# A change to a kernel

A Trainium2 kernel in raw Bass. Each change is traced through the code before it is run; then its result is given, and at the end why.

## The inputs

From the reference program:

~~~python
kernel_name = 'mk_decoder_preln_d2_seqx_r4_00baa5'
~~~

The reference program's inputs, by name, type and shape:

~~~text
x: float32 [2, 1024, 256]
ctx_768: float32 [2, 154, 192]
L0_attn_w_q: float32 [16, 16]
L0_attn_b_q: float32 [16, 16]
L0_attn_phi_q: float32 [16, 16]
L0_attn_w_k: float32 [16, 16]
L0_attn_b_k: float32 [16, 16]
L0_attn_phi_k: float32 [16, 16]
L0_attn_w_v: float32 [16, 16]
L0_attn_b_v: float32 [16, 16]
L0_attn_w_out: float32 [256]
L0_attn_b_out: float32 [256]
L0_xattn_ln1_g: float32 [256]
L0_xattn_ln1_b: float32 [256]
L0_xattn_ln2_g: float32 [192]
L0_xattn_ln2_b: float32 [192]
L0_xattn_Wq: float32 [256, 256]
L0_xattn_bq: float32 [256]
L0_xattn_Wk: float32 [192, 256]
L0_xattn_bk: float32 [256]
L0_xattn_Wv: float32 [192, 256]
L0_xattn_bv: float32 [256]
L0_xattn_Wo: float32 [256, 256]
L0_xattn_bo: float32 [256]
L0_ffn_gate_weight: float32 [8, 256]
L0_ffn_e_score_correction_bias: float32 [8]
L0_ffn_gate_proj: float32 [8, 128, 256]
L0_ffn_up_proj: float32 [8, 128, 256]
L0_ffn_down_proj: float32 [8, 256, 128]
L1_attn_q_w: float32 [256, 256]
L1_attn_q_b: float32 [256]
L1_attn_k_w: float32 [256, 256]
L1_attn_k_b: float32 [256]
L1_attn_v_w: float32 [256, 512]
L1_attn_v_b: float32 [512]
L1_attn_g_w: float32 [256, 512]
L1_attn_g_b: float32 [512]
L1_attn_o_w: float32 [512, 256]
L1_attn_o_b: float32 [256]
L1_xattn_Wq: float32 [256, 512]
L1_xattn_Wk: float32 [192, 512]
L1_xattn_Wv: float32 [192, 512]
L1_xattn_Wo: float32 [512, 256]
L1_xattn_bo: float32 [256]
L1_ffn_k0: bool [512, 1024]
L1_ffn_k1: bool [1024, 1024]
L1_ffn_k2: bool [1024, 256]
L1_ffn_s0: float32 []
L1_ffn_s1: float32 []
L1_ffn_s2: float32 []
~~~

## The kernel

This version passes the check below. Parts that the changes do not touch are left out, as marked.

~~~python
from contextlib import ExitStack
import itertools
import math
import numpy as np
import concourse.bass as bass
from concourse import mybir
from concourse.alu_op_type import AluOpType as ALU
ACT = mybir.ActivationFunctionType
F32 = mybir.dt.float32
F16 = mybir.dt.float16
BF16 = mybir.dt.bfloat16
U8 = mybir.dt.uint8
U32 = mybir.dt.uint32
AX_X = mybir.AxisListType.X
P = 128
B, S, D = 2, 1024, 256
NT = B * S // P
# ... lines 18 to 43 left out
        self.eng, self.sem, self.base, self.seen = eng, sem, 0, 0
# ... lines 45 to 51 left out
        self.before = self.base + self.seen
# ... lines 53 to 56 left out
def wait(eng, sem, n):
    if not (isinstance(n, int) and n <= 0):
        eng.wait_ge(sem, n)
QUADS, SLOTS, EXPS = 8, 9, 12
RING = 24
ROOT2 = math.sqrt(2.0)
QUADS, SLOTS, EXPS = 8, 9, 12
RING = 24
ROOT2 = math.sqrt(2.0)
QUADS, SLOTS, EXPS = 8, 9, 12
RING = 24
ROOT2 = math.sqrt(2.0)
PER_RADIAN = TABLE / (2 * math.pi)
QUADS, SLOTS, EXPS = 8, 9, 12
RING = 24
ROOT2 = math.sqrt(2.0)
PER_RADIAN = TABLE / (2 * math.pi)
QUADS, SLOTS, EXPS = 8, 9, 12
RING = 24
ROOT2 = math.sqrt(2.0)
PER_RADIAN = TABLE / (2 * math.pi)
def table_attention(nc, x, ins, early):
    with ExitStack() as ctx:
        sb = lambda n, s, d=F32: ctx.enter_context(nc.sbuf_tensor(f"t_{n}", s, d))
        signals = ctx.enter_context(Signals(nc))
        sem = lambda n: signals.new(f"t_{n}")
        ps = lambda n, s, d=F32: ctx.enter_context(nc.psum_tensor(f"t_{n}", s, d))
        ident = sb("ident", [P, P])
# ... lines 85 to 93 left out
        pT = sb("pT", [P, RING, 512])
# ... lines 95 to 129 left out
        GROUPS = QUADS // 2
# ... lines 131 to 217 left out
        def _(v):
# ... lines 219 to 226 left out
            def variances(b):
# ... lines 228 to 230 left out
                s0, s1, s2, s3 = (sm[:, k, tiles] for k in range(4))
# ... lines 232 to 235 left out
                v.scalar_tensor_tensor(s3, s1, 1.0 / D, s0, ALU.mult, ALU.add).then_inc(var_ready, 1)
# ... lines 237 to 243 left out
            def normalise(t0, t1, done):
                for t in range(t0, t1):
                    v.tensor_scalar(xn[:, t], x[:, t, :], sm[:, 2, t:t + 1], sm[:, 4, t:t + 1],
                                    ALU.subtract, ALU.mult).then_inc(done, 1)
# ... lines 248 to 328 left out
            def copy_o(g, j):
                v.wait_ge(weighed, SLOTS * g + LAST_SLOT[j] + 1)
# ... lines 331 to 346 left out
            def pre_o(n):
                t0, tiles, c0, wide = place_of(n)
# ... lines 349 to 356 left out
            def post_o(n):
                t0, tiles, c0, wide = place_of(n)
# ... lines 359 to 455 left out
        def _(a):
# ... lines 457 to 493 left out
            def copy_o(g, j):
                a.wait_ge(weighed, SLOTS * g + LAST_SLOT[j] + 1)
                if g:
                    a.wait_ge(ot_turned, 2 * (g - 1) + j + 1)
                a.copy(oT[:, j, :], ot[j][:]).then_inc(ot_copied, 1)
# ... lines 499 to 507 left out
            for h in range(2):
# ... lines 509 to 514 left out
                for c, (w, parts) in enumerate(((cosines, cos_parts), (sines, sin_parts))):
                    a.wait_ge(formed, 2 * h + 1 + c)
                    a.copy(parts[:, :, 0, 512 * h:512 * h + 512], piece(w)).then_inc(rounded, 1)
# ... lines 518 to 634 left out
CTX, CK = 154, 192
# ... lines 636 to 639 left out
class Rows:
    RING = 4
    def __init__(self, nc, ctx, signals, name, x, room):
        sb = lambda n, s, d=F32: ctx.enter_context(nc.sbuf_tensor(f"{name}_{n}", s, d))
        sem = lambda n: signals.new(f"{name}_{n}")
# ... lines 645 to 696 left out
    def high(self, a, n):
        if n % 2 == 0:
            a.wait_ge(self.nm_ready, n // 2 + 1)
        for t in (2 * n, 2 * n + 1):
            wait(a, self.turned, t - self.RING + 1)
            a.activation(self.xh[:, t % self.RING, 0, :], self.x[:, t, :], ACT.Identity, bias=self.sm[:, 0, t:t + 1], scale=self.sm[:, 3, t:t + 1]).then_inc(self.xh_ready, 1)
    def low(self, v, own, n):
# ... lines 704 to 706 left out
        for t in (2 * n, 2 * n + 1):
            v.wait_ge(own.sem, own.base + own.seen - 1 + t % 2)
            v.wait_ge(self.xh_ready, t + 1)
            wait(v, self.turned, t - self.RING + 1)
            v.tensor_tensor(self.xh[:, t % self.RING, 1, :], self.xn[:, t % 2, :], self.xh[:, t % self.RING, 0, :], ALU.subtract).then_inc(self.xn_ready, 1)
# ... lines 712 to 717 left out
    def copy(self, a, t, d):
        a.wait_ge(self.turned, t + 1)
        a.copy(self.tile(t), d.rearrange("p (c k) -> p c k", c=4)).then_inc(self.xT_ready, 1)
QSCALE = (512 // 8) ** -0.5 / WGAIN
class Opening:
    SPANS, FIRST = ((0, 4), (4, 10), (10, NT)), 2
    def __init__(self, signals, x, room):
        sem = lambda n: signals.new(f"op_{n}")
# ... lines 726 to 729 left out
        self.ident = room[:, 1280:1280 + P]
        self.qT = room[:, 1408:2432].rearrange("p (t c k) -> p t c k", t=2, c=4)
# ... lines 732 to 762 left out
    def normalise(self, a, t):
        a.wait_ge(self.nm_ready, 1 + sum(t >= n for n, _ in self.SPANS[1:]))
        wait(a, self.x_turned, t - 1)
        a.activation(self.xn[:, t % 2, :], self.x[:, t, :], ACT.Identity, bias=self.sm[:, 0, t:t + 1], scale=self.sm[:, 3, t:t + 1]).then_inc(self.normed, 1)
# ... lines 767 to 774 left out
    def high(self, a, t, ps):
        a.wait_ge(self.x_turned, t + 1)
        a.copy(self.xT[:, t % 2, 0:2, :], ps[:, 0:D].rearrange("p (c k) -> p c k", c=2)).then_inc(self.x_high, 1)
# ... lines 778 to 780 left out
    def project(self, t_, t, keys, psq):
        if t >= self.FIRST:
            t_.wait_ge(self.q_copied, t)
        t_.wait_ge(self.x_split, t + 1)
        for ec in range(4):
            for c in range(2):
                for px, pw in ((0, 0), (0, 1), (1, 0)):
                    last = t_.matmul(psq[:, P * ec:P * ec + P], keys.wq16[:, pw, c, P * ec:P * ec + P], self.xT[:, t % 2, 2 * px + c, :],
                                     start=(ec + c + px + pw == 0), stop=(c + px == 2), skip_group_check=True)
        last.then_inc(self.q_ready, 1)
    def copy_q(self, a, t, psq):
        a.wait_ge(self.q_ready, t + 1)
        a.mul(self.qT[:, t % 2].rearrange("p c k -> p (c k)"), psq[:], QSCALE).then_inc(self.q_copied, 1)
class Early:
    def __init__(self, nc, ctx, signals):
        sb = lambda n, s, d=F32: ctx.enter_context(nc.sbuf_tensor(f"ce_{n}", s, d))
# ... lines 797 to 822 left out
class Keys:
    NH, SLOTS = 8, 10
# ... lines 825 to 829 left out
        sb = lambda n, s, d=F32: ctx.enter_context(nc.sbuf_tensor(f"ck_{n}", s, d))
        sem = lambda n: signals.new(f"ck_{n}")
        self.kT = sb("kT", [P, 4, B * CTX])
# ... lines 833 to 852 left out
        self.ident = ahead.ident
        self.cT, self.ps = cT, psum
# ... lines 855 to 902 left out
        ps = self.ps[:, i % 2, :]
# ... lines 904 to 920 left out
    def step_high(self, a, i):
        kind, c = self.STEPS[i]
        a.wait_ge(self.prod, i + 1)
        if kind == "k":
            a.mul(self.kT[:, c, :], self.ps[:, i % 2, 0:B * CTX], 1.0 / WGAIN).then_inc(self.k_used, 1)
# ... lines 926 to 934 left out
    def step_product(self, t_, i):
        mm = t_.matmul
        kind, c = self.STEPS[i]
        ps = self.ps[:, i % 2, :]
# ... lines 939 to 971 left out
def single_attention(nc, x, ins, lent, keys, ahead, early, routes):
    SCALE = E1 ** -0.5
    PAIRS, RINGS = NT // 2, 4
    SPANS = ((0, 4), (4, 10), (10, NT))
    CHUNKS = ((0, P), (P, P), (2 * P, B * CTX - 2 * P))
    LO = Keys.LO_ROW
    THREE = ((0, 0), (0, 1), (1, 0))
    with ExitStack() as ctx:
        sb = lambda n, s, d=F32: ctx.enter_context(nc.sbuf_tensor(f"c0_{n}", s, d))
        signals = ctx.enter_context(Signals(nc))
        sem = lambda n: signals.new(f"c0_{n}")
        ps = lambda n, s, d=F32: ctx.enter_context(nc.psum_tensor(f"c0_{n}", s, d))
# ... lines 984 to 998 left out
        mx, rec = sb("mx", [P, 2, 2]), sb("rec", [P, 2, 2, 2])
        pn = sb("pn", [P, 2, 2, 2, P])
        pT = sb("pT", [P, 2, 2, 4, P], F16)
# ... lines 1002 to 1004 left out
        psx, pss, pst, pso, extra = ps("psx", [P, 512]), ps("pss", [P, 2, 512]), ps("pst", [P, 512]), ps("pso", [P, 512]), ps("extra", [P, 512])
        keys.borrow(ahead, early.cT, ps("keys", [P, 2, 512]))
        ident = keys.ident
# ... lines 1008 to 1018 left out
        scored, max_ready, exp_done, rec_ready, p_turned, p_high, p_split = (
            sem(n) for n in ("scored", "max_ready", "exp_done", "rec_ready", "p_turned", "p_high", "p_split"))
        out_ready, x_done = sem("out_ready"), sem("x_done")
# ... lines 1022 to 1032 left out
        def inside(p):
            return 0 <= p < PAIRS
        def two(a):
            return a.rearrange("p (b k) -> p b k", b=B)
        def tokens(k):
            c0, n = CHUNKS[k]
# ... lines 1039 to 1056 left out
        def _(g):
# ... lines 1058 to 1073 left out
            g.memset(pn[:, :, :, 1, :], 0.0).then_inc(made, 1)
# ... lines 1075 to 1087 left out
        def _(v):
# ... lines 1089 to 1129 left out
            def x_low(p):
                if inside(p):
                    v.wait_ge(x_high, p + 1)
                    v.tensor_tensor(xT[:, p % RINGS, 2:4, :], psx[:].rearrange("p (c k) -> p c k", c=2), xT[:, p % RINGS, 0:2, :], ALU.subtract).then_inc(x_split, 1)
            def maxima(p):
                if inside(p):
                    v.wait_ge(scored, p + 1)
                    wait(v, exp_done, p - 1)
                    v.tensor_reduce(mx[:, p % 2, :], two(pss[:, p % 2, 0:2 * CTX]), AX_X, ALU.max, negate=True).then_inc(max_ready, 1)
            def shares(p):
                if inside(p):
                    q = p % 2
                    v.wait_ge(exp_done, p + 1)
# ... lines 1143 to 1145 left out
            def p_low(p):
                if inside(p):
                    q = p % 2
                    v.wait_ge(p_high, p + 1)
                    v.tensor_tensor(pT[:, q, 1].rearrange("p s k -> p (s k)"), pst[:], pT[:, q, 0].rearrange("p s k -> p (s k)"), ALU.subtract).then_inc(p_split, 1)
            def add(p):
                if inside(p):
                    v.wait_ge(out_ready, p + 1)
                    v.wait_ge(rec_ready, p + 1)
                    for i in range(2):
                        t = 2 * p + i
                        last = v.scalar_tensor_tensor(x[:, t, :], pso[:, D * i:D * i + D], rec[:, p % 2, 1, i:i + 1], x[:, t, :], ALU.mult, ALU.add)
                    last.then_inc(x_done, 1)
            def woven(s):
                if s in WEIGH_OUT:
                    vo_low(WEIGH_OUT.index(s))
# ... lines 1162 to 1189 left out
            x_low(0)
# ... lines 1191 to 1204 left out
            v.scalar_tensor_tensor(row[r], extra[r, 0:B * CTX], SCALE, row_high[r], ALU.mult, ALU.subtract).then_inc(row_ready, 1)
            offsets(1)
            x_low(1)
            keys.low_of(v, 2)
            keys.low_of(v, 3)
            for s in STEPS:
# ... lines 1211 to 1213 left out
                p_low(s - 1)
                maxima(s + 1)
                if s >= 0:
                    x_low(s + 2)
# ... lines 1218 to 1243 left out
        def _(a):
# ... lines 1245 to 1247 left out
            def normalise(p):
                if inside(p):
                    a.wait_ge(nm_ready, 1 + sum(2 * p >= t0 for t0, _ in SPANS[1:]))
                    wait(a, x_turned, p - 1)
                    for t in (2 * p, 2 * p + 1):
                        a.activation(xn[:, t % 4, :], x[:, t, :], ACT.Identity, bias=sm[:, 0, t:t + 1], scale=sm[:, 3, t:t + 1]).then_inc(normed, 1)
            def high_x(p):
                if inside(p):
                    a.wait_ge(x_turned, p + 1)
                    wait(a, scored, p - RINGS + 1)
                    a.copy(xT[:, p % RINGS, 0:2, :], psx[:].rearrange("p (c k) -> p c k", c=2)).then_inc(x_high, 1)
# ... lines 1259 to 1264 left out
            def exps(p):
                if inside(p):
                    q = p % 2
                    a.wait_ge(max_ready, p + 1)
                    a.wait_ge(made, 6)
                    wait(a, p_turned, p - 1)
                    wait(a, rec_ready, p - 1)
                    for i in range(2):
                        flat = pn[:, q, i].rearrange("p s k -> p (s k)")
                        last = a.activation(flat[:, 0:CTX], pss[:, q, CTX * i:CTX * i + CTX], ACT.Exp, bias=mx[:, q, i:i + 1], scale=1.0, accum_out=flat[:, CTX:CTX + 1])
                    last.then_inc(exp_done, 1)
            def high_p(p):
                if inside(p):
                    a.wait_ge(p_turned, p + 1)
                    wait(a, out_ready, p - 1)
                    a.copy(pT[:, p % 2, 0].rearrange("p s k -> p (s k)"), pst[:]).then_inc(p_high, 1)
            def woven(s):
                if s in WEIGH_OUT:
                    b = WEIGH_OUT.index(s)
# ... lines 1284 to 1290 left out
            normalise(0)
# ... lines 1292 to 1296 left out
            normalise(1)
# ... lines 1298 to 1305 left out
            a.copy(c16[:, 0, 0, :], full[:, 0, :]).then_inc(c_high, 1)
# ... lines 1307 to 1319 left out
            a.mul(row_high[r], extra[r, 0:B * CTX], SCALE).then_inc(row_hi, 1)
            a.mul(row[0:1], extra[0:1, 0:B * CTX], SCALE).then_inc(row_hi, 1)
            high_x(1)
            normalise(2)
# ... lines 1324 to 1326 left out
            for s in STEPS:
                woven(s)
                exps(s + 1)
# ... lines 1330 to 1332 left out
                high_p(s)
                high_x(s + 3)
                normalise(s + 4)
# ... lines 1336 to 1346 left out
                if s in (7, 8):
                    for t in (2 * s - 14, 2 * s - 13):
                        routes.copy(a, t, TURNED[t % 2])
# ... lines 1350 to 1352 left out
        def _(t_):
            mm = t_.matmul
            def parted(d, pairs):
                todo = [(l[:, pl], r[:, pr]) for l, r in pairs for pl, pr in THREE]
                for n, (l, r) in enumerate(todo):
                    last = mm(d, l, r, start=(n == 0), stop=(n == len(todo) - 1))
                return last
            def turn_x(p):
                if inside(p):
                    t_.wait_ge(normed, 2 * p + 2)
                    wait(t_, x_split, p)
                    for c in range(2):
                        for i in range(2):
                            last = t_.transpose(psx[:, 2 * P * c + P * i:2 * P * c + P * i + P], xn[:, (2 * p + i) % 4, P * c:P * c + P], ident[:])
                    last.then_inc(x_turned, 1)
            def project(n):
                w = wk16 if n < 2 else wv16
                c = n % 2
                if n == 0:
                    t_.wait_ge(c_split, 2)
                    t_.wait_ge(in_split, 4)
                    t_.wait_ge(c_mid, 1)
                    t_.wait_ge(c_ends, 2)
                if n >= 2:
                    t_.wait_ge(in_split, 4)
                    t_.wait_ge(a_split, n - 1)
                parted(KV_BANK[n], [(w[0:r, :, ch, P * c:P * c + P], c16[0:r, :, ch, :]) for ch, r in ((0, P), (1, CK - P))]).then_inc(kv_made, 1)
            def score(p):
                if inside(p):
                    b, q, r = p // (PAIRS // B), p % 2, p % RINGS
                    t_.wait_ge(x_split, p + 1)
                    wait(t_, exp_done, p - 1)
                    for i in range(2):
                        d = pss[:, q, CTX * i:CTX * i + CTX]
                        for c in range(2):
                            for px, pw in THREE:
                                mm(d, xT[:, r, 2 * px + c, P * i:P * i + P], A[:, pw, c, b, :], start=(i + c + px + pw == 0), stop=False, skip_group_check=True)
                        last = mm(d, one16[:], row[:, CTX * b:CTX * b + CTX], start=False, stop=True, skip_group_check=True)
                    last.then_inc(scored, 1)
            def turn_p(p):
                if inside(p):
                    t_.wait_ge(exp_done, p + 1)
                    wait(t_, p_split, p)
                    if p == 0:
                        t_.wait_ge(kv_split, 3)
                    for k in range(4):
                        last = t_.transpose(pst[:, P * k:P * k + P], pn[:, p % 2, k // 2, k % 2, :], ident[:])
                    last.then_inc(p_turned, 1)
            def output(p):
                if inside(p):
                    b, q = p // (PAIRS // B), p % 2
                    t_.wait_ge(p_split, p + 1)
                    wait(t_, x_done, p)
                    if p % (PAIRS // B) == 0:
                        t_.wait_ge(vo_split, b + 1)
                    for i in range(2):
                        for k in range(2):
                            for pa, pw in THREE:
                                last = mm(pso[:, D * i:D * i + D], pT[:, q, pa, 2 * i + k, :], VO[:, pw, b, k, :],
                                          start=(i + k + pa + pw == 0), stop=(k + pa == 2), skip_group_check=True)
                    last.then_inc(out_ready, 1)
            def woven(s):
                if s in WEIGH_OUT:
                    weigh_out(WEIGH_OUT.index(s))
                for i in WOVEN.get(s, ()):
                    keys.step_product(t_, i)
            def weigh_out(b):
# ... lines 1420 to 1428 left out
                for n, (ec, (pv, pw)) in enumerate((ec, pp) for ec in range(2) for pp in THREE):
                    mm(d[:, 0:D], v16[:, pv, ec, CTX * b:CTX * b + P], wo16[:, pw, ec, :], start=(n == 0), stop=(n == 5), skip_group_check=True)
                mm(d[:, D:2 * D], keys.pick, bo16[:], start=False, stop=False, skip_group_check=True)
                for n, (ec, (pv, pw)) in enumerate((ec, pp) for ec in range(2) for pp in THREE):
                    last = mm(d[0:REST, D:2 * D], v16[:, pv, ec, CTX * b + P:CTX * b + CTX], wo16[:, pw, ec, :], start=False, stop=(n == 5), skip_group_check=True)
# ... lines 1434 to 1436 left out
            for k, (c0, n) in enumerate(CHUNKS):
                d, _ = tokens(k)
                t_.transpose(d[:, 0:P], early.cT[:, 0, c0:c0 + n], ident[:])
                last = t_.transpose(d[:, P:CK], early.cT[0:CK - P, 1, c0:c0 + n], ident[0:CK - P, 0:CK - P])
# ... lines 1441 to 1445 left out
            for c, r in ((0, P), (1, CK - P)):
                for k, (c0, n) in enumerate(CHUNKS):
                    last = t_.transpose(back(c)[:, c0:c0 + n], cn[0:n, k, P * c:P * c + r], ident[0:n, 0:n])
# ... lines 1449 to 1452 left out
            for ec in range(2):
                for dc in range(2):
                    last = mm(extra[:, 500 + ec:501 + ec], wq[:, dc, P * ec:P * ec + P], early.gain[:, dc, 1:2], start=(ec + dc == 0), stop=(dc == 1), skip_group_check=True)
            last.then_inc(qb_made, 1)
            project(0)
            project(1)
# ... lines 1459 to 1461 left out
            for c in range(2):
                parted(A_BANK[c], [(wqT16[:, :, ec, P * c:P * c + P], k16[:, :, ec, :]) for ec in range(2)]).then_inc(a_made, 1)
            t_.wait_ge(qb_ready, 1)
            for ec in range(2):
                last = mm(extra[0:LO + 1, 0:B * CTX], qb[:, ec, :], kfull[:, ec, :], start=(ec == 0), stop=(ec == 1))
# ... lines 1467 to 1470 left out
            for s in STEPS:
                score(s + 1)
                output(s - 2)
                if s == -1:
                    project(2)
                    project(3)
                woven(s)
                turn_p(s)
                turn_x(s + 3)
                if s == 7:
                    t_.wait_ge(lent.made, 5)
                    t_.wait_ge(vo_split, 2)
                    t_.wait_ge(x_split, PAIRS)
                if s in (7, 8):
                    for t in (2 * s - 14, 2 * s - 13):
                        routes.turn(t_, t, TURNED[t % 2], lent.id16, t - 1)
                if s == 9:
                    routes.logit(t_, 0, psl)
def headed_attention(nc, x, ins, keys, signs, rows, opening):
    NH, SLOTS = Keys.NH, Keys.SLOTS
# ... lines 1491 to 1497 stand in the diff
        sem = lambda n: signals.new(f"c1_{n}")
        ps = lambda n, s, d=F32: ctx.enter_context(nc.psum_tensor(f"c1_{n}", s, d))
        x_split = opening.x_split
# ... lines 1501 to 1514 stand in the diff
        STEPS = range(-1, NT + 4)
        def inside(t):
# ... lines 1517 to 1526 stand in the diff
            def weigh_rest(t):
# ... lines 1528 to 1534 stand in the diff
            own.link(g.memset(pn[:, :, NH, Keys.ONE_AT:Keys.ONE_AT + 1], 1.0))
            signs.identity(g, own)
            for s in STEPS:
                weigh_rest(s - 1)
                if s == 2:
                    opening.power(g, 2)
                signs.on_gpsimd(g, own, s)
                if s == 1:
                    rows.constants(g)
                if s in (10, 14):
                    rows.power(g, (s - 10) // 4)
        @block.vector
        def _(v):
            own = Tally(v, s_v)
            L = own.link
            def x_low(t):
                if inside(t) and t >= opening.FIRST:
                    opening.low(v, t, psx)
            def maxima(t, j):
                if inside(t):
                    if j == 0:
                        wait(v, exp_done, 3 * (t - 1))
                        v.wait_ge(two_scored, t + 1)
                    else:
# ... lines 1559 to 1565 stand in the diff
                    v.wait_ge(exp_done, 3 * (t + 1))
# ... lines 1567 to 1594 stand in the diff
                if s == 2:
                    opening.statistics(v, own, 2)
                    opening.spread(v, own, 2)
                if s == 4:
                    opening.offsets(v, 2)
                if s in (7, 8):
                    v.wait_ge(x_done, 2 * s - 12)
                    rows.statistics(v, own, 2 * s - 14, 2 * s - 12)
                if s == 9:
                    rows.spread(v, own, 0)
                if s == 11:
                    rows.offsets(v, 0)
                if s in (12, 13):
                    rows.low(v, own, s - 12)
# ... lines 1609 to 1618 left out
        def _(a):
            def normalise(t):
                if inside(t) and t >= opening.FIRST + 2:
                    opening.normalise(a, t)
            def high_x(t):
                if inside(t) and t >= opening.FIRST:
                    a.wait_ge(q_ready, t - 1)
                    opening.high(a, t, psx)
            def copy_q(t):
                if inside(t) and t >= opening.FIRST:
                    wait(a, scored, 2 * (t - 1))
                    wait(a, two_scored, t - 1)
                    opening.copy_q(a, t, psq)
            def exps(t, j):
                if inside(t):
                    q, k = t % 2, FIRST[j]
                    a.wait_ge(max_ready, 3 * t + j + 1)
                    if j == 0:
# ... lines 1637 to 1663 stand in the diff
                if s in (16, 17):
                    rows.high(a, s - 14)
                for t in TURN_AT.get(s, ()):
                    rows.copy(a, t, ROW_BANKS[t % 2])
        @block.tensor
        def _(t_):
            mm = t_.matmul
            three = ((0, 0), (0, 1), (1, 0))
            def turn_x(t):
                if inside(t) and t >= opening.FIRST:
                    opening.turn(t_, t, psx)
            def project(t):
                if inside(t) and t >= opening.FIRST:
                    opening.project(t_, t, keys, psq)
            def score(t):
                if inside(t):
# ... lines 1680 to 1726 stand in the diff
                    if t % 2:
                        t_.wait_ge(q_copied, NT)
                    rows.turn(t_, t, ROW_BANKS[t % 2], signs.id16, t - 1)
NE = 8
WSCALE = 64.0
NBLK, BT = 4, 512
class Lent:
    def __init__(self, nc, ctx, signals):
        sb = lambda n, s, d=F32: ctx.enter_context(nc.sbuf_tensor(f"gw_{n}", s, d))
        self.raw = sb("raw", [P, 3, 2048])
        self.parts = [sb(n, [P, 2, 2048], F16) for n in ("gate", "up", "down")]
        self.landed = [signals.new(f"gw_landed{j}") for j in range(3)]
        self.high_done, self.low_done = signals.new("gw_high_done"), signals.new("gw_low_done")
        self.id16 = sb("id16", [P, P], F16)
        self.limit, self.after = sb("limit", [P, NE]), sb("after", [P, NE, NE])
# ... lines 1742 to 1777 left out
class Routes(Rows):
    def __init__(self, nc, ctx, signals, x, room):
        super().__init__(nc, ctx, signals, "mr", x, room)
        sb = lambda n, s, d=F32: ctx.enter_context(nc.sbuf_tensor(f"mr_{n}", s, d))
        sem = lambda n: signals.new(f"mr_{n}")
# ... lines 1783 to 1785 left out
        self.s, self.sc = sb("s", [P, NT, NE]), sb("sc", [P, TPB, NE])
        self.grp, self.cnt4, self.cnt8, self.den = sb("grp", [P, TPB, 4]), sb("cnt4", [P, TPB, 4]), sb("cnt8", [P, TPB, NE]), sb("den", [P, TPB])
        self.gt, self.below = sb("gt", [P, TPB, NE, NE]), sb("below", [P, TPB, NE])
        self.cw16 = sb("cw16", [P, NT, 2, NE], F16)
# ... lines 1790 to 1807 left out
    def copy_weights(self, a, b, psw, lent):
        a.wait_ge(self.cw_turned, b + 1)
        a.copy(lent.cwT[0:2 * NE, BT * b:BT * b + BT], psw).then_inc(self.cwT_ready, 1)
# ... lines 1811 to 1826 left out
    def among(self, v, own, vals, n, top, lent):
# ... lines 1828 to 1833 left out
        own.mark(v.tensor_reduce(top, above, AX_X, ALU.add))
        L(v.tensor_reduce(below, above.rearrange("p t i j -> p t j i"), AX_X, ALU.add))
# ... lines 1836 to 1847 left out
    def choice(self, v, own, b, lent):
# ... lines 1849 to 1852 left out
        L(v.tensor_reduce(den[:], s, AX_X, ALU.add))
# ... lines 1854 to 1858 left out
def experts(nc, x, ins, lent, ahead, routes):
    with ExitStack() as ctx:
        sb = lambda n, s, d=F32: ctx.enter_context(nc.sbuf_tensor(f"m_{n}", s, d))
        signals = ctx.enter_context(Signals(nc))
        sem = lambda n: signals.new(f"m_{n}")
        ps = lambda n, s, d=F32: ctx.enter_context(nc.psum_tensor(f"m_{n}", s, d))
# ... lines 1865 to 1877 left out
        psx = shared.bitcast(F16)[:, 512:1024]
# ... lines 1879 to 1902 left out
        def _(v):
# ... lines 1904 to 1918 left out
            def add(b):
                v.wait_ge(down, (b + 1) * NE)
                for j in range(4):
                    ins_ = v.scalar_tensor_tensor(x[:, 4 * b + j, :], acc[:, j, :], 1.0 / WSCALE, x[:, 4 * b + j, :], ALU.mult, ALU.add)
                ins_.then_inc(added, 1)
# ... lines 1924 to 1928 left out
            for n in range(NBLK * NE):
# ... lines 1930 to 1935 left out
                if b + 1 < NBLK:
# ... lines 1937 to 1940 left out
                    if e in TILES_AT:
                        routes.low(v, own, 2 * (b + 1) + TILES_AT.index(e))
# ... lines 1943 to 1950 left out
        def _(a):
# ... lines 1952 to 1958 left out
            def high(n):
# ... lines 1960 to 1962 left out
                a.copy(hp[:, n % 3, 0, :], h[:, n % 2, :]).then_inc(hi_done, 1)
            gate(0)
            routes.copy_weights(a, 0, psw, lent)
            for n in range(1, NBLK * NE):
# ... lines 1967 to 1969 left out
                if b + 1 < NBLK:
                    t = TPB * (b + 1)
                    if e == TILES_AT[0]:
                        routes.high(a, 2 * b + 2)
                        routes.copy(a, t, psx)
                    if e == TILES_AT[1]:
                        routes.high(a, 2 * b + 3)
                        routes.copy(a, t + 1, psx)
                        routes.copy(a, t + 2, psx)
                    if e == LOGITS_AT:
                        routes.copy(a, t + 3, psx)
# ... lines 1981 to 1986 left out
        def _(t_):
            mm = t_.matmul
            t_.wait_ge(lent.made, 5)
            def gate_up(n):
                b, e, k = n // NE, n % NE, n % 2
                for w, d, s in ((gw, psg[:, k, :], g_ready), (uw, psu[:, k, :], u_ready)):
                    if n >= 2:
                        t_.wait_ge(silu_done if w is gw else h_ready, n - 1)
                    for c in range(2):
                        for px, pw in ((0, 0), (0, 1), (1, 0)):
                            last = mm(d, w[:, pw, 1024 * c + P * e:1024 * c + P * e + P], routes.block(b)[:, 2 * px + c, :],
# ... lines 1998 to 2006 left out
                mm(psc[:, 0, :], pick[:, e, :], cwT[:, BT * b:BT * b + BT], start=True, stop=True).then_inc(u_ready, 1)
            def project(n):
                b, e, k = n // NE, n % NE, n % 3
                t_.wait_ge(parts_done, n + 1)
                if n == 0:
                    t_.wait_ge(lent.low_done, 6)
                if e == 0 and b:
                    t_.wait_ge(added, b)
                for j in range(4):
                    for ph_, pw in ((0, 0), (0, 1), (1, 0)):
                        last = mm(acc[:, j, :], hp[:, k, ph_, P * j:P * j + P], dw[:, pw, D * e:D * e + D],
                                  start=(e == 0 and j % 2 == 0 and ph_ + pw == 0), stop=(e == NE - 1 and ph_ == 1), skip_group_check=True)
                last.then_inc(down, 1)
# ... lines 2020 to 2022 left out
            for n in range(2, NBLK * NE + 2):
# ... lines 2024 to 2027 left out
                if b + 1 < NBLK:
                    if e == TILES_AT[1]:
                        routes.turn(t_, t + 1, psx, id16, t + 1)
                    if e == LOGITS_AT:
                        routes.turn(t_, t + 3, psx, id16, t + 3)
                project(n - 2)
                if b + 1 < NBLK:
                    if e in TILES_AT:
                        routes.turn(t_, t + 2 * TILES_AT.index(e), psx, id16, t + 2 * TILES_AT.index(e))
# ... lines 2037 to 2040 left out
                if (b, e) == (NBLK - 1, 0):
                    t_.wait_ge(routes.xT_ready, NT)
# ... lines 2043 to 2045 left out
VC = VD + 1
# ... lines 2047 to 2068 left out
class Ahead:
    SPANS = ((0, 4), (4, 12), (12, NT))
# ... lines 2071 to 2073 left out
        sb = lambda n, s, d=F32: ctx.enter_context(nc.sbuf_tensor(f"ra_{n}", s, d))
        sem = lambda n: signals.new(f"ra_{n}")
# ... lines 2076 to 2079 left out
        self.ident = sb("ident", [P, P])
# ... lines 2081 to 2100 left out
        self.last = room[:, 4096:4096 + 1536]
# ... lines 2102 to 2172 left out
    def high(self, a, t, ps):
        a.wait_ge(self.turned, t + 1)
        a.copy(self.xT[:, 0:2, P * t:P * t + P], ps[:, 0:2 * P].rearrange("p (c k) -> p c k", c=2)).then_inc(self.high_done, 1)
# ... lines 2176 to 2189 left out
    def high_two(self, a, t, ps):
        a.wait_ge(self.turned, t + 2)
        a.copy(self.two(0, t), ps.rearrange("p (i c k) -> p i c k", i=2, c=2)).then_inc(self.high_done, 2)
# ... lines 2193 to 2215 left out
    def rotated_high_first(self, a, ps):
        parts, heads = self.parts_first(ps)
        a.wait_ge(self.rot_done, 1)
        a.copy(parts[:, :, :, 0:KD], heads).then_inc(self.rot_high, 1)
# ... lines 2220 to 2312 left out
def retention(nc, x, ins, ahead, opening, keys):
    with ExitStack() as ctx:
        sb = lambda n, s, d=F32: ctx.enter_context(nc.sbuf_tensor(f"r_{n}", s, d))
        signals = ctx.enter_context(Signals(nc))
        sem = lambda n: signals.new(f"r_{n}")
        ps = lambda n, s, d=F32: ctx.enter_context(nc.psum_tensor(f"r_{n}", s, d))
        psq, psv = ps("psq", [P, 512]), ps("psv", [P, 512])
        ptr = ps("ptr", [P, 512])
        pss = ps("pss", [P, 2, 512])
        pso = ps("pso", [P, 2, 512])
# ... lines 2323 to 2350 left out
        def inside(t):
            return 0 <= t < NT
        def turned_parts(t):
            return rot[:, t % ROTS] if t else ahead.rot0
        def upto(eng, s, n):
            if n > 0:
                eng.wait_ge(s, min(n, NT))
        STEPS = range(-2, NT + 3)
        FIRST = 4
# ... lines 2360 to 2417 left out
        def _(v):
# ... lines 2419 to 2433 left out
            def x_low(t):
                if inside(t) and t >= FIRST:
                    ahead.low(v, t, psq)
# ... lines 2437 to 2449 left out
            def centre(t):
                if inside(t):
# ... lines 2452 to 2457 left out
                    v.tensor_reduce(sm[:, q, 1, :], sq[:], AX_X, ALU.add).then_inc(sq_used, 1)
            def rotate(t):
                if inside(t) and t:
# ... lines 2461 to 2471 left out
                    v.tensor_tensor(psq[:], psq[:], rb[:], ALU.add).then_inc(rot_done, 1)
# ... lines 2473 to 2490 left out
            def add(t):
                if inside(t):
                    v.wait_ge(o_ready, t + 1)
                    v.scalar_tensor_tensor(x[:, t, :], psd[:, 256:512], 1.0 / GAIN, x[:, t, :], ALU.mult, ALU.add).then_inc(x_added, 1)
# ... lines 2495 to 2524 left out
        def _(a):
            def squares(t):
                if inside(t):
# ... lines 2528 to 2531 left out
                    a.copy(cen[:, q].rearrange("p (a h) d -> p a h d", a=2), heads[:, :, :, 0:VD]).then_inc(cen_done, 1)
                    wait(a, sq_used, t)
                    a.activation(sq[:].rearrange("p (a h) d -> p a h d", a=2), heads, ACT.Square, scale=VD ** -0.5).then_inc(sq_done, 1)
            def high(t, j):
                if inside(t):
# ... lines 2537 to 2539 left out
                    a.copy(att[:, t % 2, 0, 2 * j:2 * j + 2].rearrange("p h g m -> p (h g m)"), pss[:].rearrange("p j m -> p (j m)")).then_inc(hi_done, 1)
            def copy_turned(t, n, turned, done):
                if inside(t):
# ... lines 2543 to 2546 left out
                    a.copy(qkT[:, t % 2, which].rearrange("p a g m -> p (a g m)"), ptr16[:, 0:wide]).then_inc(done, 1)
            def rotated_high(t):
                if inside(t) and t:
# ... lines 2550 to 2552 left out
                    a.copy(turned_parts(t)[:, 0:2, :, 0:KD], psq[:].rearrange("p (a h d) -> p a h d", a=2, h=HR)).then_inc(rot_high, 1)
# ... lines 2554 to 2569 left out
            def z_high(t):
                if inside(t):
                    a.wait_ge(z_turned, t + 1)
                    wait(a, o_ready, t - 1)
                    a.copy(zT[:, t % 2, 0].rearrange("p c m -> p (c m)"), ptr[:]).then_inc(zhi_done, 1)
# ... lines 2575 to 2610 left out
        def _(t_):
            mm = t_.matmul
            t_.wait_ge(ahead.made, 3)
            def score(t, half):
                if inside(t):
                    q = t % 2
                    if half == 0:
                        t_.wait_ge(k_copied, t + 1)
                        wait(t_, lo_done, 2 * t)
                    else:
                        t_.wait_ge(lo_done, 2 * t + 1)
                    for g in range(4):
                        for j in range(2):
                            h = 2 * half + j
                            r = slice(32 * h, 32 * h + 32)
                            mm(pss[:, j, P * g:P * g + P], qkT[r, q, 1, g, :], qkT[r, q, 0, g, :], start=(g == 0), stop=False, skip_group_check=True)
                        for j in range(2):
                            h = 2 * half + j
                            r = slice(32 * h, 32 * h + 32)
                            last = mm(pss[:, j, P * g:P * g + P], qkT[r, q, 2, g, :], qkT[r, q, 0, g, :], start=False, stop=True, skip_group_check=True)
                    last.then_inc(scored, 1)
            def weigh(t):
                if inside(t):
# ... lines 2634 to 2640 left out
                    for g in range(4):
                        bank, c0 = g // 2, 4 * VC * (g % 2)
# ... lines 2643 to 2651 left out
            def project(t, d, c0, done):
                todo = [(xT[:, 2 * px + c, P * t:P * t + P], w16[:, pw, c, c0:c0 + 512]) for c in range(2) for px, pw in ((0, 0), (0, 1), (1, 0))]
                for i, (l, r) in enumerate(todo):
                    last = mm(d, l, r, start=(i == 0), stop=(i == len(todo) - 1))
                last.then_inc(done, 1)
# ... lines 2657 to 2671 left out
            def output(t):
                if inside(t):
                    q = t % 2
                    if t == 0:
                        t_.wait_ge(ahead.o_split, 1)
                        t_.wait_ge(ahead.b_ready, 1)
                    t_.wait_ge(z_split, t + 1)
                    wait(t_, x_added, t)
                    upto(t_, kept_state, t + 3)
                    todo = [(zT[:, q, pz, c, :], wo16[:, pw, c, :]) for c in range(4) for pz, pw in ((0, 0), (0, 1), (1, 0))]
                    todo += [(one16[:], b16[:, 0:D])]
                    for i, (l, r) in enumerate(todo):
                        last = mm(psd[:, 256:512], l, r, start=(i == 0), stop=(i == len(todo) - 1), skip_group_check=True)
                    last.then_inc(o_ready, 1)
# ... lines 2686 to 2725 left out
            for s in STEPS:
# ... lines 2727 to 2742 left out
                if s == NT:
                    t_.wait_ge(rot_low, NT)
                    t_.wait_ge(lo_done, 2 * NT)
# ... lines 2746 to 2753 left out
        sb = lambda n, s, d=F32: ctx.enter_context(nc.sbuf_tensor(f"fs_{n}", s, d))
        sem = lambda n: signals.new(f"fs_{n}")
# ... lines 2756 to 2804 left out
        to, left, right, op = todo[n]
# ... lines 2806 to 2815 left out
def signed_ffn(nc, x, ins, out, signs, rows, keys, room):
    with ExitStack() as ctx:
        sb = lambda n, s, d=F32: ctx.enter_context(nc.sbuf_tensor(f"f_{n}", s, d))
        signals = ctx.enter_context(Signals(nc))
        sem = lambda n: signals.new(f"f_{n}")
        ps = lambda n, s, d=F32: ctx.enter_context(nc.psum_tensor(f"f_{n}", s, d))
# ... lines 2822 to 2840 left out
        acc, psx = ps("acc", [P, 2, D]), ps("psx", [P, 2, 512], F16)
# ... lines 2842 to 2850 left out
        CHUNKS = (0, 4, 1, 5, 2, 6, 3, 7)
# ... lines 2852 to 2857 left out
        def raw_parts(b, i):
            n, bank = CHUNKS[i], tile_bank(b, i)
# ... lines 2860 to 2900 left out
        def _(v):
# ... lines 2902 to 2940 left out
            def add(b, j, bank):
                for t in (TPB * b + j, TPB * b + j + 1):
                    v.wait_ge(summed, TPB * b + j + 2)
                    v.scalar_tensor_tensor(x[:, t, :], bank[:, t % 2, :], signs.sign[:, 5:6], x[:, t, :], ALU.mult, ALU.add).then_inc(added, 1)
# ... lines 2945 to 3005 left out
        def _(a):
# ... lines 3007 to 3015 left out
            def token_high(b, i, j):
# ... lines 3017 to 3022 left out
                a.copy(tm[:, b % 2, 0, i, j], hf[i][j]).then_inc(t_high, 1)
# ... lines 3024 to 3027 left out
            def keep(u, done, into, freed, kept):
                a.wait_ge(done, u + 1)
                wait(a, freed, u - 1)
                a.copy(into[u % 2], halves(z[u % 2])).then_inc(kept, 1)
# ... lines 3032 to 3099 left out
        def _(t_):
            mm = t_.matmul
            def tile(b, i):
                n, bank = CHUNKS[i], tile_bank(b, i)
# ... lines 3104 to 3168 left out
            def sums(b, j, bank):
                if j % 2 == 0:
                    wait(t_, added, TPB * b + (j if bank is acc else 0))
# ... lines 3172 to 3261 left out
def laid_out(a):
    flat = lambda n, *axes: np.ascontiguousarray(a[n].transpose(*axes))
# ... lines 3264 to 3274 left out
    for to, n in (("gateT", "gate_proj"), ("upT", "up_proj"), ("downT", "down_proj")):
# ... lines 3276 to 3291 left out
~~~

## The check

Each version is built for the chip and then run in the instruction-level simulator with its race detector on. The run must end, and the outputs must be finite and agree with the reference within bounds. A version can fail by a data race, a semaphore race, a deadlock, NaN or inf, wrong values, a read of memory that it has not written, or a refusal by the build. The simulator fills memory that was never written with NaN and refuses most reads of bytes that still belong to an earlier tile. The race detector takes semaphore waits and drains, with what follows from them, as order. Queue order serves between TensorE's matmuls and transposes, except in the row-tile case below; on another engine it does not order a compute instruction's write after an earlier compute instruction's read, whatever the distance. It also counts as data races, when nothing orders them, two engines on one PSUM bank and 32-partition quadrant, reads included; two matmuls from different row tiles of one tiling mode into one bank and quadrant; and two Pool instructions in which different Q7 cores both read or both write the same 16 partitions, the cores being counted from each operand's start partition. A wait on an engine's compute instruction covers its earlier compute instructions. Most reads of SBUF or PSUM bytes last written under another tensor's name are refused, padding included.

## Change 1, to the kernel above

~~~diff
--- before.py
+++ after.py
@@ -1491,7 +1491,8 @@
     BANKS = ((0, 2, 4), (1, 3, 5), (6, 7))
     ORDER = (6, 1, 0, 3, 2, 7, 4, 5)
     FIRST = (2, 0, 1)
-    GROUPS = ((1, 4, 8), (0, 0, 4), (0, 8, 10))
+    RING, LAST = 5, NT - 1
+    GROUPS = ((3, 4, 8), (4, 0, 4), (0, 8, 10))
     with ExitStack() as ctx:
         sb = lambda n, s, d=F32: ctx.enter_context(nc.sbuf_tensor(f"c1_{n}", s, d))
         signals = ctx.enter_context(Signals(nc))
@@ -1501,14 +1502,15 @@
         qT, q_ready, q_copied = opening.qT, opening.q_ready, opening.q_copied
         mx, tot = sb("mx", [P, 2, 9]), sb("tot", [P, 2, 2, NH])
         pt, pn = sb("pt", [P, 2, NH, CTX]), sb("pn", [P, 2, SLOTS, P])
-        pT = sb("pT", [P, 2, 2, SLOTS, P], F16)
+        ph, pT = sb("ph", [P, 2, 2, SLOTS, P], F16), sb("pT", [P, 2, 2, SLOTS, P], F16)
         ident = opening.ident
-        psx, psq, pss, pst, pso = ps("psx", [P, 512]), ps("psq", [P, 512]), ps("pss", [P, 3, 512]), ps("pst", [P, 2, 512]), ps("pso", [P, 512])
+        psx, psq, pss, pso = ps("psx", [P, 512]), ps("psq", [P, 512]), ps("pss", [P, RING, 512]), ps("pso", [P, 512])
         s_v, s_g = sem("s_v"), sem("s_g")
         max_ready, exp_done = sem("max_ready"), sem("exp_done")
         six_scored, two_scored, scored = sem("six_scored"), sem("two_scored"), sem("scored")
         total_ready, main_weighed, rest_weighed, p_turned, p_high, p_split = (
             sem(n) for n in ("total_ready", "main_weighed", "rest_weighed", "p_turned", "p_high", "p_split"))
+        parted_high, parted, p_landed = sem("parted_high"), sem("parted"), sem("p_landed")
         out_ready, x_done = sem("out_ready"), sem("x_done")
         TURN_AT = {NT - 2: (0,), NT - 1: (1, 2), NT: (3,)}
         ROW_BANKS = (psx.bitcast(F16)[:, 512:1024], psq.bitcast(F16)[:, 0:512])
@@ -1517,10 +1519,16 @@
             return 0 <= t < NT
         def flat(a):
             return a.rearrange("p s k -> p (s k)")
+        def bank(t, k):
+            return (3 * t + FIRST.index(k)) % RING
         block = ctx.enter_context(nc.Block())
         @block.sync
         def _(sp):
             signs.load(sp, ins)
+            for t in range(LAST):
+                sp.wait_ge(parted, t + 1)
+                wait(sp, out_ready, t - 1)
+                sp.dma_start(pT[:, t % 2].rearrange("p a s k -> p (a s) k"), ph[:, t % 2].rearrange("p a s k -> p (a s k)"), transpose=True).then_inc(p_landed, 16)
         @block.gpsimd
         def _(g):
             own = Tally(g, s_g)
@@ -1528,7 +1536,7 @@
                 if inside(t):
                     q = t % 2
                     g.wait_ge(total_ready, t + 1)
-                    wait(g, p_turned, 3 * (t - 1))
+                    wait(g, parted, t - 1)
                     rest = pn[:, q, NH:SLOTS, :].rearrange("p g (h k) -> p (g h) k", k=32)[:, :, 0:REST]
                     g.tensor_tensor(rest, pt[:, q, :, P:CTX], tot[:, q, 1, :].unsqueeze(2).broadcast_to((P, NH, REST)), ALU.mult).then_inc(rest_weighed, 1)
             own.link(g.memset(pn[:, :, NH:SLOTS, :], 0.0))
@@ -1559,7 +1567,7 @@
                         v.wait_ge(scored, 2 * t + 2)
                     k = FIRST[j]
                     n = len(BANKS[k])
-                    v.tensor_reduce(mx[:, t % 2, 3 * k:3 * k + n], pss[:, k, 0:n * CTX].rearrange("p (h k) -> p h k", k=CTX), AX_X, ALU.max, negate=True).then_inc(max_ready, 1)
+                    v.tensor_reduce(mx[:, t % 2, 3 * k:3 * k + n], pss[:, bank(t, k), 0:n * CTX].rearrange("p (h k) -> p h k", k=CTX), AX_X, ALU.max, negate=True).then_inc(max_ready, 1)
             def weigh(t):
                 if inside(t):
                     q = t % 2
@@ -1567,28 +1575,32 @@
                     wait(v, rest_weighed, t - 1)
                     v.reciprocal(tot[:, q, 1, :], tot[:, q, 0, :]).then_inc(total_ready, 1)
                     v.wait_ge(total_ready, t + 1)
-                    wait(v, p_turned, 3 * (t - 1))
+                    wait(v, parted, t - 1)
                     v.tensor_tensor(pn[:, q, 0:NH, :], pt[:, q, :, 0:P], tot[:, q, 1, :].unsqueeze(2).broadcast_to((P, NH, P)), ALU.mult).then_inc(main_weighed, 1)
+            def part_low(t):
+                if inside(t) and t < LAST:
+                    q = t % 2
+                    v.wait_ge(parted_high, t + 1)
+                    v.tensor_tensor(flat(ph[:, q, 1]), flat(pn[:, q]), flat(ph[:, q, 0]), ALU.subtract).then_inc(parted, 1)
             def p_low(t, j):
-                if inside(t):
-                    q = t % 2
-                    bank, a, b = GROUPS[j]
-                    v.wait_ge(p_high, 3 * t + j + 1)
-                    v.tensor_tensor(flat(pT[:, q, 1, a:b, :]), pst[:, bank, 0:P * (b - a)], flat(pT[:, q, 0, a:b, :]), ALU.subtract).then_inc(p_split, 1)
+                if t == LAST:
+                    b, s0, s1 = GROUPS[j]
+                    v.wait_ge(p_high, j + 1)
+                    v.tensor_tensor(flat(pT[:, t % 2, 1, s0:s1, :]), pss[:, b, 0:P * (s1 - s0)], flat(pT[:, t % 2, 0, s0:s1, :]), ALU.subtract).then_inc(p_split, 1)
             def add(t):
                 if inside(t):
                     v.wait_ge(out_ready, t + 1)
                     v.scalar_tensor_tensor(x[:, t, :], pso[:, 0:D], 1.0 / XSCALE, x[:, t, :], ALU.mult, ALU.add).then_inc(x_done, 1)
             for s in STEPS:
-                x_low(s + 1)
-                p_low(s - 2, 1)
+                maxima(s, 0)
                 weigh(s - 1)
-                add(s - 3)
-                p_low(s - 2, 2)
-                maxima(s, 0)
+                for j in range(3):
+                    p_low(s - 1, j)
                 maxima(s, 1)
-                p_low(s - 1, 0)
                 maxima(s, 2)
+                x_low(s + 2)
+                part_low(s - 1)
+                add(s - 4)
                 if s == 0:
                     signs.scales(v)
                 signs.on_vector(v, s - 1)
@@ -1637,27 +1649,33 @@
                         wait(a, main_weighed, t - 1)
                         wait(a, rest_weighed, t - 1)
                     for n, h in enumerate(BANKS[k]):
-                        last = a.activation(pt[:, q, h, :], pss[:, k, n * CTX:n * CTX + CTX], ACT.Exp,
+                        last = a.activation(pt[:, q, h, :], pss[:, bank(t, k), n * CTX:n * CTX + CTX], ACT.Exp,
                                             bias=mx[:, q, 3 * k + n:3 * k + n + 1], scale=1.0, accum_out=tot[:, q, 0, h:h + 1])
                     last.then_inc(exp_done, 1)
+            def part_high(t):
+                if inside(t) and t < LAST:
+                    q = t % 2
+                    a.wait_ge(main_weighed, t + 1)
+                    a.wait_ge(rest_weighed, t + 1)
+                    wait(a, p_landed, 16 * (t - 1))
+                    a.copy(flat(ph[:, q, 0]), flat(pn[:, q])).then_inc(parted_high, 1)
             def high_p(t, j):
-                if inside(t):
-                    q = t % 2
-                    bank, b0, b1 = GROUPS[j]
-                    a.wait_ge(p_turned, 3 * t + j + 1)
+                if t == LAST:
+                    b, s0, s1 = GROUPS[j]
+                    a.wait_ge(p_turned, j + 1)
                     if j == 0:
                         wait(a, out_ready, t - 1)
-                    a.copy(flat(pT[:, q, 0, b0:b1, :]), pst[:, bank, 0:P * (b1 - b0)]).then_inc(p_high, 1)
+                    a.copy(flat(pT[:, t % 2, 0, s0:s1, :]), pss[:, b, 0:P * (s1 - s0)]).then_inc(p_high, 1)
             for s in STEPS:
+                exps(s, 0)
                 high_x(s + 2)
-                high_p(s - 2, 2)
-                normalise(s + 4)
-                high_p(s - 1, 0)
-                exps(s, 0)
-                high_p(s - 1, 1)
+                part_high(s - 1)
+                for j in range(3):
+                    high_p(s - 1, j)
                 exps(s, 1)
                 exps(s, 2)
-                copy_q(s + 1)
+                normalise(s + 4)
+                copy_q(s + 2)
                 signs.on_scalar(a, s)
                 if s in (11, 12):
                     rows.high(a, s - 11)
@@ -1680,47 +1698,45 @@
                     b, q = t // TB, t % 2
                     t_.wait_ge(q_copied, t + 1)
                     for n, h in enumerate(ORDER):
-                        if n == 0:
-                            wait(t_, exp_done, 3 * t)
+                        k, c0 = next((k, CTX * hs.index(h)) for k, hs in enumerate(BANKS) if h in hs)
+                        if n < 3:
+                            wait(t_, exp_done, 3 * t + FIRST.index(k) - RING + 1)
                         if h == 7:
                             t_.wait_ge(six_scored, t + 1)
-                        k, c0 = next((k, CTX * hs.index(h)) for k, hs in enumerate(BANKS) if h in hs)
                         r = slice(64 * (h % 2), 64 * (h % 2) + 64)
-                        last = mm(pss[:, k, c0:c0 + CTX], qT[r, q, h // 2, :], keys.kT[r, h // 2, CTX * b:CTX * b + CTX],
+                        last = mm(pss[:, bank(t, k), c0:c0 + CTX], qT[r, q, h // 2, :], keys.kT[r, h // 2, CTX * b:CTX * b + CTX],
                                   start=(c0 == 0), stop=True, skip_group_check=True)
                         if h in (4, 5, 6, 7):
                             last.then_inc({6: six_scored, 7: two_scored}.get(h, scored), 1)
             def turn_p(t, j):
-                if inside(t):
-                    bank, a, b = GROUPS[j]
+                if t == LAST:
+                    b, s0, s1 = GROUPS[j]
                     if j == 0:
                         t_.wait_ge(main_weighed, t + 1)
-                        wait(t_, p_split, 3 * (t - 1) + 1 if t else 0)
-                    if j == 1:
-                        wait(t_, p_split, 3 * t)
                     if j == 2:
                         t_.wait_ge(rest_weighed, t + 1)
-                        t_.wait_ge(p_split, 3 * t + 2)
-                    for k in range(a, b):
-                        last = t_.transpose(pst[:, bank, P * (k - a):P * (k - a) + P], pn[:, t % 2, k, :], ident)
+                    for k in range(s0, s1):
+                        last = t_.transpose(pss[:, b, P * (k - s0):P * (k - s0) + P], pn[:, t % 2, k, :], ident)
                     last.then_inc(p_turned, 1)
             def output(t):
                 if inside(t):
                     b, q = t // TB, t % 2
-                    t_.wait_ge(p_split, 3 * (t + 1))
+                    if t < LAST:
+                        t_.wait_ge(p_landed, 16 * (t + 1))
+                    else:
+                        t_.wait_ge(p_split, 3)
                     wait(t_, x_done, t)
                     todo = [(pT[:, q, pa, k, :], keys.VO[:, pw, b, k, :]) for k in range(SLOTS) for pa, pw in three]
                     for n, (l, r) in enumerate(todo):
                         last = mm(pso[:, 0:D], l, r, start=(n == 0), stop=(n == len(todo) - 1))
                     last.then_inc(out_ready, 1)
             for s in STEPS:
-                turn_p(s - 1, 0)
-                turn_p(s - 1, 1)
-                project(s + 1)
-                output(s - 2)
+                score(s + 1)
+                project(s + 2)
                 turn_x(s + 3)
-                turn_p(s - 1, 2)
-                score(s + 1)
+                for j in range(3):
+                    turn_p(s - 1, j)
+                output(s - 3)
                 for t in TURN_AT.get(s, ()):
                     t_.wait_ge(signs.made, 1)
                     t_.wait_ge(x_split, NT)
~~~

### Trace

1. The hunks, in order.
   - Constants: `RING, LAST = 5, NT - 1`; `GROUPS` now names banks 3, 4, 0 of `pss`.
   - Allocations: new `ph` (fp16, 2·2·10·128·2 = 10,240 bytes per partition); `pss` grows from 3 to 5 banks; `pst` goes; new semaphores `parted_high`, `parted`, `p_landed`.
   - `bank(t, k)` is added. The sync queue gains 15 transposing DMAs from `ph` to `pT`, all on `p_landed`.
   - GpSimd: `weigh_rest` waits on `parted` in place of `p_turned`.
   - Vector: `maxima` reads `bank(t, k)`, `weigh` waits on `parted`, `part_low` is new, `p_low` runs only for tile 15, and the step order changes.
   - Scalar: `exps` reads `bank(t, k)`, `part_high` is new, `high_p` runs only for tile 15, and the order changes.
   - TensorE: `score` uses ring waits, `turn_p` runs only for tile 15, `output` waits on `p_landed`, and the order changes.

2. PSUM space. `psx` 1, `psq` 1, `pss` 5, `pso` 1 make 8 banks of 2 KiB, which is all of PSUM and no more. The SBUF total cannot be formed from the printed lines; `ph` adds 10 KiB.

3. Ring of score banks. Slot number is 3t + FIRST.index(k), with index(2)=0, index(0)=1, index(1)=2. `ORDER` starts 6, 1, 0, whose banks are k=2, 1, 0, so the condition `n < 3` meets each bank once, at its `start=True` head. The wait is `exp_done` ≥ slot − 4, and the slot's earlier user is slot − 5, whose exps bring the count to slot − 4. At t=2: slots 6, 7, 8 reuse banks 1, 2, 3 from slots 1, 2, 3, and the waits are 2, 4, 3. Exps waits for the maximum, so the Vector read is covered too. Heads of different parity share a bank only for 6 and 7, and `t_.wait_ge(six_scored, t + 1)` orders those. Reuse of a bank across row tiles goes through `exp_done`. The ring holds.

4. Can the new order deadlock? In step s, `score(s + 1)` needs at most `exp_done` 3s+1, that is `exps(s, 0)`, now first on Scalar. That needs `maxima(s, 0)`, first on Vector, which needs `score(s)` of the step before. `part_high(s - 1)` needs `weigh(s - 1)`, which needs all exps of s−1. `project(s + 2)` needs `x_low(s + 2)`, which needs `high_x(s + 2)` and the maxima of s, all fed by earlier steps. `copy_q(s + 2)` needs `scored` 2(s+1), from scores 0..s. `output(s - 3)` needs `add(s - 4)`, reached in the same Vector step with no need of that output. No cycle appears.

5. Last tile. t=15 has slots 45, 46, 47 on banks 0, 1, 2. `turn_p` uses banks 3, 4, 0 after `main_weighed` 16, which follows `exp_done` 48, so every bank is free. Groups cover slots 4–8, 0–4, 8–10, at most 512 columns each. `pT[:, 1]` was last read by `output(13)`, and `wait(a, out_ready, t - 1)` = 14 closes that. `add(s - 4)` reaches 15 at s=19, the last step. `rows.statistics` at s=7 wants `x_done` 2, and four adds have been issued by then.

6. Operands of the DMA. The source is fp16 [128, 2560], the destination SBUF [128, 20, 128], issued from SP. By the Trainium skill's DMA page the transpose takes 2-byte data, HWDGE and an SBUF destination with partitions in multiples of 16; all hold. No second transposing stream is printed in this block. The operands are legal as far as that goes.

7. Reuse of `pn` and `ph`. `pn[:, q]` is rewritten after `parted` ≥ t−1, which covers `part_low(t − 2)`, and that follows `part_high(t − 2)`. The GpSimd memsets come before `rest_weighed`, on which `part_high` waits. `ph[:, q, 0]` is rewritten after `wait(a, p_landed, 16 * (t - 1))`, meant as DMAs 0..t−2. Everything now hangs on what a count of `p_landed` proves.

8. How many DMAs can be in flight on `p_landed`? The issue loop waits `parted` ≥ t+1 and `out_ready` ≥ t−1.
   - t=0: `parted` 1, nothing else. DMA 0 goes out.
   - t=1: `parted` 2; `out_ready` 0 is skipped. `part_high(1)` waits `p_landed` 0, also skipped. So `parted` can reach 2 with DMA 0 still moving, and DMA 1 goes out on the same semaphore.
   - `output(0)` then waits `p_landed` ≥ 16. DMA 0's sixteen increments meet it, and so do increments of DMA 1 mixed with some of DMA 0's.

9. Does another path order DMA 1 behind DMA 0's landing? On Vector, `part_low(1)` is in s=2, after `maxima(2, ·)`, `weigh(1)` and `x_low(4)`; the scores for tile 2 are issued at s=1, while `output(0)` is not issued until s=3. On Scalar the first wait that touches `p_landed` is `part_high(2)` at s=3, for 16, which has the same ambiguity. Nothing closes it.

10. Middle trip, t=7. DMA 8 needs `parted` 9 and `out_ready` 7. `out_ready` 7 means `output(6)`, which waited for 16·7, so DMA 6 was sought. `part_high(8)` waits 16·7 also. DMA 7 may be in flight when DMA 8 starts, and `output(7)` waits for 128. The overlap recurs on every tile up to the last pair, 13 and 14.

11. Could queue order on SP serve instead? The skill's DMA page says completion is not FIFO per issuing engine, and that two DMAs in flight sharing one semaphore let a wait pass before the earlier one has fully landed; it asks for one semaphore per in-flight slot. Here there are two `pT` slots and one semaphore. So the wait in `output(0)` can be met by different increments, and the matmuls on `pT[:, 0]` could read bytes that DMA 0 has still to write.

12. Weighing. Bank arithmetic, queue order and the last-tile route hold. The fault met first is the shared `p_landed`: DMAs 0 and 1 increment it unordered while `output(0)` and `part_high(2)` wait for 16. A semaphore race is the direct form; a data race on `pT` is its consequence. The remaining doubts are whether the detector takes two DMAs of one queue as ordered, and the unseen SBUF total. The forecast is a semaphore race on `p_landed`.

Verdict before the run: it fails with a semaphore race (chance of passing: 25 in 100).

### Result

The version failed with a semaphore race.

~~~text
SemaphoreRace: Activation (I-12852) waits for semaphore $163 c1_p_landed >= 16, which can be met by SP (I-12198) (incremented it to 16) and also by SP (I-12200) (incremented it to 32): on hardware the wait may pass after either.
~~~

## Trying a fix

Step 8 found it: I-12198 and I-12200 are DMAs 0 and 1, taking `c1_p_landed` to 16 and 32 unordered, and the wait for 16 is `part_high(2)`. Each slot needs its own semaphore. Step 4 missed a deadlock at s=16: `add(12)` stands behind `p_low(15, 0)`; it moves up.

~~~diff
--- before.py
+++ after.py
@@ -1511,5 +1511,5 @@
         total_ready, main_weighed, rest_weighed, p_turned, p_high, p_split = (
             sem(n) for n in ("total_ready", "main_weighed", "rest_weighed", "p_turned", "p_high", "p_split"))
-        parted_high, parted, p_landed = sem("parted_high"), sem("parted"), sem("p_landed")
+        parted_high, parted, p_landed = sem("parted_high"), sem("parted"), [sem(f"p_landed{q}") for q in range(2)]
         out_ready, x_done = sem("out_ready"), sem("x_done")
         TURN_AT = {NT - 2: (0,), NT - 1: (1, 2), NT: (3,)}
@@ -1529,5 +1529,5 @@
                 sp.wait_ge(parted, t + 1)
                 wait(sp, out_ready, t - 1)
-                sp.dma_start(pT[:, t % 2].rearrange("p a s k -> p (a s) k"), ph[:, t % 2].rearrange("p a s k -> p (a s k)"), transpose=True).then_inc(p_landed, 16)
+                sp.dma_start(pT[:, t % 2].rearrange("p a s k -> p (a s) k"), ph[:, t % 2].rearrange("p a s k -> p (a s k)"), transpose=True).then_inc(p_landed[t % 2], 16)
         @block.gpsimd
         def _(g):
@@ -1595,4 +1595,5 @@
                 maxima(s, 0)
                 weigh(s - 1)
+                add(s - 4)
                 for j in range(3):
                     p_low(s - 1, j)
@@ -1601,5 +1602,4 @@
                 x_low(s + 2)
                 part_low(s - 1)
-                add(s - 4)
                 if s == 0:
                     signs.scales(v)
@@ -1658,5 +1658,5 @@
                     a.wait_ge(main_weighed, t + 1)
                     a.wait_ge(rest_weighed, t + 1)
-                    wait(a, p_landed, 16 * (t - 1))
+                    wait(a, p_landed[q], 16 * (t // 2))
                     a.copy(flat(ph[:, q, 0]), flat(pn[:, q])).then_inc(parted_high, 1)
             def high_p(t, j):
@@ -1723,5 +1723,5 @@
                     b, q = t // TB, t % 2
                     if t < LAST:
-                        t_.wait_ge(p_landed, 16 * (t + 1))
+                        t_.wait_ge(p_landed[q], 16 * (t // 2 + 1))
                     else:
                         t_.wait_ge(p_split, 3)
~~~

DMA t+2 needs `parted` t+3, hence `part_high(t + 2)`, which now waits for DMA t on that slot's semaphore, so no count is ambiguous. `add(12)` waits only for `output(12)`, issued at s=15, and frees `output(13)`, then `high_p(15, 0)`. One more semaphore is used. The remaining risks are left-out lines of `signs` and `rows`, and the transposed layout; a pass is likely. Chance of passing: 80 in 100.

The patched version passed the check.

The run confirms that one semaphore per slot ends the race, and that the moved `add` leaves no deadlock; the patched version was not run on a chip. The patch cures both faults and keeps DMAs 0 and 1 in flight together. Vector now meets the wait of `add(s - 4)` before `maxima(s, 1)` and `maxima(s, 2)`. No run tested that move alone, so the deadlock rests on the code.

## Why change 1 failed

The first rule, for DMAs that share a semaphore: a DMA's increment that a wait does not count must be ordered after that wait or after the increments that it counts. DMA 1's increment is ordered after neither the wait for 16 nor DMA 0's increment. Before the change no DMA filled `pT`; Scalar and Vector wrote it, and `output` waited on `p_split`, which one in-order engine raised.

The second rule is that a queue must not place an instruction that others need behind a wait that depends on it. At s=16, `p_low(15, 0)` waits for `p_high` 1. `high_p(15, 0)` waits for `out_ready` 14, so for `output(13)`, which waits for `x_done` 13, so for `add(12)`, further down the same Vector queue. The loop of the change that puts `p_low` above `add(s - 4)` makes this cycle, and the race was reported first.

A chip could compute wrong results from the race. The DMA page reports stale data when two DMAs in flight share a semaphore, so `output(0)` could read `pT` before it lands, and `part_high(2)` could overwrite `ph` while DMA 0 still reads it.

The trace in hindsight. Steps 8 and 9 decided it, naming the very wait in the message, `part_high(2)` for 16.

Step 4 is false: "No cycle appears", and `add(s - 4)` is "reached in the same Vector step with no need of that output". At s=16 `add(12)` stands behind `p_low(15, 0)`, which needs `output(13)`, which needs `add(12)`. Step 12's "queue order and the last-tile route hold" falls with it. In step 3 the waits 2, 4, 3 stand in the order in which `ORDER` issues the heads; for slots 6, 7, 8 they are 2, 3, 4.

The result settles that SP queue order does not order the two increments. The patched version's build settles the SBUF total for `ph`.

To carry over. When DMAs into alternating slots share one semaphore, check whether a second can be issued before the first is awaited. If it can, give each slot its own, and check that a slot's next DMA is issued only after its last one has been awaited. When a last-tile special path joins a reordered loop, trace its waits through every queue at that step.
